# A change to a kernel

A Trainium2 kernel in Tile. Each change is traced through the code before it is run; then its result is given, and at the end why.

## The inputs

From the reference program:

~~~python
kernel_name = 'mk_prb_d2_jaxref_r4_18b752'
~~~

The reference program's inputs, by name, type and shape:

~~~text
L0_attn_x: float32 [8, 512, 256]
L0_attn_W_DKV: float32 [256, 64]
L0_attn_W_UK: float32 [64, 256]
L0_attn_W_UV: float32 [64, 256]
L0_attn_W_UQ: float32 [256, 256]
L0_attn_W_O: float32 [256, 256]
L0_ffn_w1_w: float32 [1024, 256]
L0_ffn_w1_s: float32 [1024]
L0_ffn_w2_w: float32 [1024, 256]
L0_ffn_w2_s: float32 [1024]
L0_ffn_h1_w: float32 [1024, 1024]
L0_ffn_h1_s: float32 [1024]
L0_ffn_h2_w: float32 [1024, 1024]
L0_ffn_h2_s: float32 [1024]
L0_ffn_w3_w: float32 [256, 1024]
L0_ffn_w3_s: float32 [256]
L1_attn_Wqkv: float32 [768, 256]
L1_attn_Wout: float32 [256, 256]
L1_attn_Wpos: float32 [16, 4]
L1_attn_coeffs: float32 [4, 101]
L1_ffn_controller: float32 [256, 16, 4]
L1_ffn_f1: float32 [256, 16, 4, 64]
L1_ffn_f2: float32 [16, 4, 64, 256]
L1_ffn_bias: float32 [16, 4, 64]
~~~

## The kernel

This version passes the check below. Parts that the changes do not touch are left out, as marked.

~~~python
from collections import deque
from contextlib import ExitStack
import numpy as np
import concourse.bass as bass
import concourse.tile as tile
from concourse import mybir
from concourse._compat import with_exitstack
from concourse.masks import make_identity
F32 = mybir.dt.float32
F32R = mybir.dt.float32r
I32 = mybir.dt.int32
BF16 = mybir.dt.bfloat16
AF = mybir.ActivationFunctionType
ALU = mybir.AluOpType
AX = mybir.AxisListType
PSUM = bass.MemoryType.PSUM
DRAM = bass.MemoryType.DRAM
P = 128
B, S, D = 8, 512, 256
NT = B * S // P
TPB = S // P
H, HD = 16, 16
LAT = 64
HID = 1024
NO = HID // P
NTAP, NFILT, RES = 101, 4, 128
ES, ESZ, NE = 64, 64, 16
SKEW = 896
BIG = 1e30
EPS = 1e-5
C_GM = 0
C_TIE = 8
C_REV = 24
C_CAUSAL = 152
C_AFTER = 664
C_ALL = 792
def shape_constants():
    p = np.arange(P)
    c = np.zeros((P, C_ALL), np.float32)
    c[:, C_GM : C_GM + 8] = (p // NE)[:, None] == np.arange(8)[None, :]
    c[:, C_TIE : C_TIE + NE] = np.float32(1e-6) * (np.arange(NE, dtype=np.float32) * np.float32(1.0 / (NE - 1)))
    c[:, C_REV : C_REV + P] = np.eye(P)[::-1]
    c[:, C_CAUSAL : C_CAUSAL + S] = np.where(np.arange(S)[None, :] - 384 > p[:, None], BIG, 0.0)
    c[:, C_AFTER : C_AFTER + P] = np.where(p[:, None] > p[None, :], BIG, 0.0)
    proto = np.arange(RES, dtype=np.float32) * np.float32(1.0 / (RES - 1))
    dist = np.abs(np.arange(2 * S - 1) - (S - 1)).astype(np.float32) / np.float32(S - 1)
    idx = np.clip(np.round(dist * np.float32(RES - 1)).astype(np.int32), 0, RES - 1)
    at = idx[None, :] - np.arange(NTAP)[:, None]
    ramp = np.zeros((NTAP, 2 * S), np.float32)
    ramp[:, : 2 * S - 1] = np.where(at >= 0, proto[np.maximum(at, 0)], 0.0)
    return c, ramp
@with_exitstack
def block_kernel(ctx: ExitStack, tc: tile.TileContext, a: dict, out: bass.AP):
    nc = tc.nc
    cpool = ctx.enter_context(tc.tile_pool(name="const", bufs=1))
    dram = ctx.enter_context(tc.tile_pool(name="dram", bufs=1, space=DRAM))
    turn = [0]
    def evacuate(dst, src):
        turn[0] ^= 1
        if turn[0]:
            nc.vector.tensor_copy(dst, src)
        else:
            nc.scalar.copy(dst, src)
    x = {}
    def fetch_x(pool, b, src):
        x[b] = pool.tile([P, TPB, D], F32, tag="x", name="x")
        nc.sync.dma_start(x[b], src[b * S : (b + 1) * S, :].rearrange("(t p) d -> p t d", p=P))
    def leave_x(b, dst):
        nc.sync.dma_start(dst[b * S : (b + 1) * S, :].rearrange("(t p) d -> p t d", p=P), x[b])
    x1d = dram.tile([B * S, D], F32, name="x1d")
    x2d = dram.tile([B * S, D], F32, name="x2d")
    xnd = dram.tile([B * P, 2 * S], F32, name="xnd")
    cst = cpool.tile([P, C_ALL], F32, name="cst")
    nc.scalar.dma_start(cst, a["cst"])
    ident = cpool.tile([P, P], F32, name="ident")
    make_identity(nc, ident)
    def load_k(pool, name, width, eng, k=D):
        t = pool.tile([P, k // P, width], F32, name=name)
        eng.dma_start(t, a[name].rearrange("(k p) n -> p k n", p=P))
        return t
    mv = cpool.tile([P, 2, NT, 2], F32, name="mv")
    rstd = cpool.tile([P, 2, NT], F32, name="rstd")
    def norm_stats(layer, b, pool):
        for _ in norm_steps(layer, b, pool):
            pass
    def norm_steps(layer, b, pool):
        for t in range(TPB):
            st = pool.tile([P, 6], F32, tag="bn", name="bn")
            nc.vector.bn_stats(st, x[b][:, t, :])
            nc.vector.bn_aggr(mv[:, layer, b * TPB + t, :], st)
        ve = pool.tile([P, TPB], F32, tag="ve", name="ve")
        nc.vector.tensor_scalar_add(ve, mv[:, layer, b * TPB : (b + 1) * TPB, 1], EPS)
        sd = pool.tile([P, TPB], F32, tag="sd", name="sd")
# ... lines 94 to 96 left out
        r0 = pool.tile([P, TPB], F32, tag="r0", name="r0")
        nc.vector.reciprocal(r0, sd)
        r2 = pool.tile([P, TPB], F32, tag="r2", name="r2")
# ... lines 100 to 103 left out
    def normalise(layer, b, t, dst):
        i = b * TPB + t
        nc.vector.tensor_scalar(
            dst, x[b][:, t, :], mv[:, layer, i, 0:1], rstd[:, layer, i : i + 1], ALU.subtract, ALU.mult
        )
    def transpose_tiles(srcs, dst, psum, tag):
        for _ in transpose_steps(srcs, dst, psum, tag, evacuate):
            pass
    def transpose_steps(srcs, dst, psum, tag, evacuate):
        for i in range(0, len(srcs), 2):
            ps = psum.tile([P, 2, 2, P], F32, tag=tag, name="xT_ps")
            for j in range(2):
                for d in range(2):
                    nc.tensor.transpose(ps[:, d, j, :], srcs[i + j][:, d * P : (d + 1) * P], ident)
            yield
            evacuate(
                dst[:, :, i * P : (i + 2) * P],
                ps.rearrange("p d j q -> p d (j q)"),
            )
            yield
    ROW_M = 96
    identb = cpool.tile([P, P], BF16, name="identb")
    nc.vector.tensor_copy(identb, ident)
    after = cpool.tile([P, P], BF16, name="after")
    nc.vector.tensor_copy(after, cst[:, C_AFTER : C_AFTER + P])
    def split(pool, ps, scale, dst):
        hi = pool.tile([P, S], F32R, tag="hi", name="hi")
        nc.scalar.activation(hi, ps, AF.Copy, scale=scale)
        lo = pool.tile([P, S], F32R, tag="lo", name="lo")
        nc.vector.scalar_tensor_tensor(lo, ps, scale, hi.bitcast(F32), ALU.mult, ALU.subtract)
        rows = dst.rearrange("(h l i) t -> l h i t", l=2, i=HD)
        for part, t in enumerate((hi, lo)):
            nc.sync.dma_start(rows[part], t.bitcast(F32))
    ORDERED = {mybir.EngineType.PE, mybir.EngineType.DVE, mybir.EngineType.Activation}
    class Attention:
        def __init__(self, st, causal, order, lag, stacks, bias_of, w_out, prep, done, cn_bufs):
            self.causal, self.order, self.lag, self.bias_of = causal, order, lag, bias_of
            self.w_out, self.prep, self.done = w_out, prep, done
            pool = lambda name, bufs, **k: st.enter_context(tc.tile_pool(name=name, bufs=bufs, **k))
            self.ps_s = pool("ps_s", 2, space=PSUM)
            self.ps_t = pool("ps_t", 3, space=PSUM)
            self.ps_c = pool("ps_c", 1, space=PSUM)
            self.ps_m = pool("ps_m", 2, space=PSUM)
            self.fixed = pool("stacks", 1)
            self.work = pool("aw", 2)
            self.pts = pool("pts", 10)
            self.prp = pool("prep", 2)
            self.cnp = pool("cn", cn_bufs)
            self.stacks = []
            for i in range(stacks):
                qs = self.fixed.tile([P, 4, S], F32R, name=f"qs{i}")
                ks = self.fixed.tile([P, 4, S], F32R, name=f"ks{i}")
                for t, v in ((qs, 0.0), (ks, -1.0)):
                    nc.gpsimd.memset(t[64:, :, :].bitcast(F32), 0.0)
                nc.gpsimd.memset(ks[ROW_M : ROW_M + 2, :, :].bitcast(F32), -1.0)
                self.stacks.append((qs, ks))
            self.vst = []
            for i in range(2 if causal else 1):
                v = self.fixed.tile([P, 4, TPB, 4, 2 * HD], F32, name=f"vst{i}")
                nc.gpsimd.memset(v, 1.0)
                self.vst.append(v)
            self.qd = {b: dram.tile([2 * D, S], F32, name=f"qd{int(causal)}{b}") for b in range(B)}
            self.kd = {b: dram.tile([2 * D, S], F32, name=f"kd{int(causal)}{b}") for b in range(B)}
            self.vd = {b: dram.tile([P, 4 * S], F32, name=f"vd{int(causal)}{b}") for b in range(B)}
            self.jobs = {}
            self.cn = {}
            self.tasks = deque()
        def keep_v(self, b, t, v_ps):
            nc.vector.tensor_copy(
                self.vst[b % len(self.vst)][:, :, t : t + 2, :, :HD].rearrange("p g j r e -> p j g r e"),
                v_ps.rearrange("p j (g r e) -> p j g r e", g=4, e=HD),
            )
        def leave_v(self, b):
            nc.sync.dma_start(self.vd[b], self.vst[b % len(self.vst)].rearrange("p g j r e -> p (g j r e)"))
        def load(self, t):
            if t >= len(self.order):
                return
            b, g = self.order[t]
            qs, ks = self.stacks[t % len(self.stacks)]
            rows = slice(g * 8 * HD, (g + 1) * 8 * HD)
            q = self.qd[b][rows, :].rearrange("(r p) t -> p r t", p=2 * HD)
            k = self.kd[b][rows, :].rearrange("(r p) t -> p r t", p=2 * HD)
            for i in range(2):
                nc.sync.dma_start(qs[32 * i : 32 * i + 32].bitcast(F32), q)
            nc.sync.dma_start(ks[0:32].bitcast(F32), k)
            nc.sync.dma_start(ks[32:48].bitcast(F32), k[16:32])
            nc.sync.dma_start(ks[48:64].bitcast(F32), k[0:16])
            v = self.work.tile([P, TPB, 4, 2 * HD], F32, tag="v", name="v", bufs=len(self.stacks))
            nc.sync.dma_start(v.rearrange("p j r e -> p (j r e)"), self.vd[b][:, g * S : (g + 1) * S])
            least = self.work.tile([P, TPB, 4], F32, tag="least", name="least", bufs=3)
            self.jobs[t] = {"qs": qs, "ks": ks, "v": v, "least": least, "p": {}}
        def first(self, s, r):
            t, c = divmod(s, 4)
            job = self.jobs[t]
            width = (c + 1) * P if self.causal else S
            n = max(width, 256)
            ps = self.ps_s.tile([P, S], F32, tag="s", name="s_ps")
            nc.tensor.matmul(
                ps[:, :n],
                lhsT=job["qs"][:ROW_M, r, c * P : (c + 1) * P],
                rhs=job["ks"][:ROW_M, r, :n],
                start=True,
                stop=True,
            )
            if self.causal:
                add = cst[:, C_CAUSAL + 384 - c * P : C_CAUSAL + S]
            else:
                add = self.bias_of(self.order[t][1], r, c)
            junk = self.work.tile([P, S], F32, tag="junk", name="junk")
            nc.vector.tensor_tensor_reduce(
                junk[:, :width], ps[:, :width], add, 1.0, 3e38, ALU.add, ALU.min, job["least"][:, c, r : r + 1]
            )
        def maxima(self, t):
            job = self.jobs[t]
            parts = self.work.tile([P, TPB, 2, 4], F32R, tag="parts", name="parts")
            nc.vector.tensor_copy(parts[:, :, 0, :], job["least"])
            nc.vector.tensor_tensor(parts[:, :, 1, :], job["least"], parts[:, :, 0, :].bitcast(F32), ALU.subtract)
            yield
            ps = self.ps_m.tile([8, S], F32, tag="m", name="m_ps")
            for c in range(TPB):
                nc.tensor.transpose(
                    ps[:, c * P : (c + 1) * P], parts[:, c].rearrange("p l r -> p (l r)").bitcast(F32), ident
                )
            yield True
            rows = self.work.tile([8, S], F32R, tag="rows", name="rows")
            nc.scalar.copy(rows, ps)
            for part in range(2):
                nc.sync.dma_start(
                    job["qs"][ROW_M + part : ROW_M + part + 1].bitcast(F32), rows[4 * part : 4 * part + 4, :].bitcast(F32)
                )
            yield
        def second(self, n, r):
            t, j = divmod(n, 4)
            job = self.jobs[t]
            lo = j * P if self.causal else 0
            base = min(lo, 256)
            ps = self.ps_t.tile([P, S], F32, tag="t", name="t_ps")
            nc.tensor.matmul(
                ps[:, base:],
                lhsT=job["ks"][:, r, j * P : (j + 1) * P],
                rhs=job["qs"][:, r, base:],
                start=True,
                stop=not self.causal,
            )
            pt = self.pts.tile([P, S], F32, tag="pt", name="pt")
            src = ps
            if self.causal:
                nc.tensor.matmul(ps[:, lo : lo + P], lhsT=identb, rhs=after, start=False, stop=True)
            else:
                nc.vector.tensor_tensor(pt, ps, self.bias_of(self.order[t][1], r, j), ALU.add)
                src = pt
            nc.scalar.activation(pt[:, lo:], src[:, lo:], AF.Exp, scale=-1.0)
            job["p"][j, r] = pt
        def weigh(self, n):
            t, j = divmod(n, 4)
            job = self.jobs[t]
            lo = j * P if self.causal else 0
            if j == 0:
                job["ctx"] = self.ps_c.tile([P, S], F32, tag="c", name="ctx_ps")
            for r in range(4):
                nc.tensor.matmul(
                    job["ctx"][32 * r : 32 * r + 32, lo:],
                    lhsT=job["v"][:, j, r, :],
                    rhs=job["p"].pop((j, r))[:, lo:],
                    start=(j == 0),
                    stop=(j == 3),
                )
        def finish(self, t):
            b, g = self.order[t]
            cx = self.work.tile([P, S], F32, tag="cx", name="cx")
            nc.scalar.copy(cx, self.jobs[t]["ctx"])
            del self.jobs[t]
            yield
            tp = self.ps_m.tile([P, TPB, P], F32, tag="m", name="tp_ps")
            for c in range(TPB):
                nc.tensor.transpose(tp[:, c, :], cx[:, c * P : (c + 1) * P], ident)
            yield True
            by_head = tp.rearrange("p c (r e) -> p c r e", e=2 * HD)
            inv = self.work.tile([P, TPB, 4], F32, tag="inv", name="inv")
            nc.vector.reciprocal(inv, by_head[:, :, :, HD])
            if b not in self.cn:
                self.cn[b] = self.cnp.tile([P, TPB, D], F32, tag="cn", name="cn")
            nc.vector.tensor_tensor(
                self.cn[b][:, :, g * 4 * HD : (g + 1) * 4 * HD].rearrange("p c (r e) -> p c r e", e=HD),
                by_head[:, :, :, :HD],
                inv.unsqueeze(3).to_broadcast([P, TPB, 4, HD]),
                ALU.mult,
            )
            yield
            if g < 3:
                return
            cn = self.cn.pop(b)
            cnT = self.work.tile([P, 2, S], F32, tag="cnT", name="cnT")
            for d in range(2):
                ps = self.ps_m.tile([P, S], F32, tag="m", name="ct_ps")
                for c in range(TPB):
                    nc.tensor.transpose(ps[:, c * P : (c + 1) * P], cn[:, c, d * P : (d + 1) * P], ident)
                yield True
                nc.scalar.copy(cnT[:, d, :], ps)
                yield
            for c in range(0, TPB, 2):
                ps = self.ps_m.tile([P, 2, D], F32, tag="m", name="o_ps")
                for i in range(2):
                    for d in range(2):
                        nc.tensor.matmul(
                            ps[:, i, :],
                            lhsT=cnT[:, d, (c + i) * P : (c + i + 1) * P],
                            rhs=self.w_out[:, d, :],
                            start=(d == 0),
                            stop=(d == 1),
                        )
                yield True
                nc.vector.tensor_add(x[b][:, c : c + 2, :], x[b][:, c : c + 2, :], ps)
                yield
            self.done(b)
        def run(self, extra):
            jobs = len(self.order)
            behind, urgent, held = deque(), deque(), [None]
            def advance(queue, n=1):
                for _ in range(n):
                    while queue:
                        try:
                            next(queue[0])
                            break
                        except StopIteration:
                            queue.popleft()
            def close():
                while held[0] or urgent or behind:
                    queue = held[0] or urgent or behind
                    try:
                        held[0] = queue if next(queue[0]) else None
                        return
                    except StopIteration:
                        queue.popleft()
                        held[0] = None
            for task in extra(-1):
                for _ in task:
                    pass
            self.load(0)
            for n in range(-self.lag, 4 * jobs + 1):
                s = n + self.lag
                if s < 4 * jobs and s % 4 == 0:
                    while self.tasks:
                        advance(self.tasks)
                    self.tasks.extend(extra(s // 4))
                if s < 4 * jobs and s % 4 == 2:
                    self.load(s // 4 + 1)
                for r in range(4):
                    if s < 4 * jobs:
                        self.first(s, r)
                    if 0 <= n < 4 * jobs:
                        self.second(n, r)
                    if r == 1 and 0 <= n - 1 < 4 * jobs:
                        self.weigh(n - 1)
                        if n % 4 == 0:
                            behind.append(self.finish(n // 4 - 1))
                    close()
                    advance(self.tasks)
                if s < 4 * jobs and s % 4 == 3:
                    urgent.append(self.maxima(s // 4))
            while behind or urgent:
                close()
    def project(pool, psum, tag, lhs_of, rhs_of, nk, n_chunks, keep):
        for m in range(n_chunks):
            ps = psum.tile([P, S], F32, tag=tag, name="proj_ps")
            for k in range(nk):
                nc.tensor.matmul(ps, lhsT=lhs_of(k, m), rhs=rhs_of(k), start=(k == 0), stop=(k == nk - 1))
            yield None
            keep(m, ps)
            yield None
    vbias = dram.tile([H, 2 * S], F32, name="vbias")
    with ExitStack() as layer0:
        wpool = layer0.enter_context(tc.tile_pool(name="ffw", bufs=1))
        scales = {}
        for name in ("s1", "s2", "sh1", "sh2"):
            scales[name] = wpool.tile([P, NO], F32, name=name)
            nc.gpsimd.dma_start(scales[name], a[name])
        s3 = wpool.tile([P, D], F32, name="s3")
        nc.gpsimd.dma_start(s3, a["s3"].partition_broadcast(P))
        ffw = (("w1T", D, HID), ("w2T", D, HID), ("h1T", HID, HID), ("h2T", HID, HID), ("w3T", HID, D))
        copied = {n: dram.tile([k, w], F32, name=f"{n}_c") for n, k, w in ffw}
        somed = dram.tile([P, 1], I32, name="somed")
        flag = wpool.tile([1, 1], I32, name="flag")
        def look_at_weights(pool):
            bits = pool.tile([P, HID], I32, name="bits")
            nc.vector.memset(bits, 0)
            for n, k, w in ffw:
                nc.gpsimd.dma_start(copied[n], a[n])
                rows = HID // w
                for r in range(0, k // P, rows):
                    st = pool.tile([P, rows, w], F32, tag="st", name="st", bufs=2)
                    nc.gpsimd.dma_start(st, a[n][r * P : (r + rows) * P, :].rearrange("(k p) n -> p k n", p=P))
                    yield
                    nc.vector.tensor_tensor(
                        bits, bits, st.rearrange("p k n -> p (k n)").bitcast(I32), ALU.bitwise_or
                    )
                    yield
            some = pool.tile([P, 1], I32, name="some")
            nc.vector.tensor_single_scalar(bits, bits, 4095, ALU.bitwise_and)
            nc.vector.tensor_reduce(some, bits, AX.X, ALU.max)
            nc.sync.dma_start(somed, some)
            row = pool.tile([1, P], I32, name="row")
            nc.sync.dma_start(row, somed.rearrange("p o -> o p"))
            nc.vector.tensor_reduce(flag, row, AX.X, ALU.max)
            yield
        with ExitStack() as st:
            qkvw = st.enter_context(tc.tile_pool(name="qkvw", bufs=1))
            wdkv = load_k(qkvw, "wdkv", LAT, nc.scalar)
            wuq = load_k(qkvw, "wuq", D, nc.scalar)
            wuk = qkvw.tile([LAT, D], F32, name="wuk")
            nc.scalar.dma_start(wuk, a["wuk"])
            wuv = qkvw.tile([LAT, D], F32, name="wuv")
            nc.scalar.dma_start(wuv, a["wuv"])
            wo = load_k(qkvw, "wo", D, nc.scalar)
            xpool = st.enter_context(tc.tile_pool(name="x0", bufs=4))
            sp = st.enter_context(tc.tile_pool(name="setup", bufs=1))
            looks = look_at_weights(sp)
            coef = sp.tile([NFILT, NTAP], F32, name="coef")
            nc.gpsimd.dma_start(coef, a["coeffs"])
            wpos = sp.tile([NFILT, H], F32, name="wpos")
            nc.gpsimd.dma_start(wpos, a["wposT"])
            def bias_by_distance():
                t_ps = att.ps_m.tile([NTAP, H], F32, tag="m", name="t_ps")
                nc.tensor.matmul(t_ps, lhsT=coef, rhs=wpos, start=True, stop=True)
                yield
                taps = sp.tile([NTAP, H], F32, name="taps")
                nc.vector.tensor_scalar_mul(taps, t_ps, -1.0)
                yield
                for i in range(2):
                    half = slice(i * S, (i + 1) * S)
                    ramp = sp.tile([NTAP, S], F32, tag="ramp", name="ramp")
                    nc.gpsimd.dma_start(ramp, a["ramp"][:, half])
                    vb_ps = att.ps_m.tile([H, S], F32, tag="m", name="vb_ps")
                    nc.tensor.matmul(vb_ps, lhsT=taps, rhs=ramp, start=True, stop=True)
                    yield
                    vb = sp.tile([H, S], F32, tag="vb", name="vb")
                    evacuate(vb, vb_ps)
                    nc.gpsimd.dma_start(vbias[:, half], vb)
                    yield
            def prep0(b):
                pool, psum = att.prp, att.ps_m
                fetch_x(xpool, b, a["x"])
                yield
                yield from norm_steps(0, b, pool)
                xn = [pool.tile([P, D], F32, tag="xn", name="xn", bufs=4) for _ in range(TPB)]
                for t in range(TPB):
                    normalise(0, b, t, xn[t])
                    if t % 2:
                        yield
                xnT = pool.tile([P, 2, S], F32, tag="xnT", name="xnT")
                for i in range(0, TPB, 2):
                    yield from transpose_steps(xn[i : i + 2], xnT[:, :, i * P : (i + 2) * P], psum, "m", evacuate)
                nc.sync.dma_start(xnd[b * P : (b + 1) * P, :], xnT.rearrange("p k n -> p (k n)"))
                c_ps = psum.tile([LAT, S], F32, tag="m", name="c_ps")
                for k in range(2):
                    nc.tensor.matmul(c_ps, lhsT=wdkv[:, k, :], rhs=xnT[:, k, :], start=(k == 0), stop=(k == 1))
                ckv = pool.tile([LAT, S], F32, tag="ckv", name="ckv")
                yield
                evacuate(ckv, c_ps)
                yield
                yield from project(
                    pool, psum, "m", lambda k, m: wuq[:, k, m * P : (m + 1) * P], lambda k: xnT[:, k, :], 2, 2,
                    lambda m, ps: split(pool, ps, -(HD**-0.5), att.qd[b][2 * m * P : 2 * (m + 1) * P, :]),
                )
                yield from project(
                    pool, psum, "m", lambda k, m: wuk[:, m * P : (m + 1) * P], lambda k: ckv, 1, 2,
                    lambda m, ps: split(pool, ps, 1.0, att.kd[b][2 * m * P : 2 * (m + 1) * P, :]),
                )
                for t in range(0, TPB, 2):
                    v_ps = psum.tile([P, 2, D], F32, tag="m", name="v_ps")
                    for j in range(2):
                        nc.tensor.matmul(
                            v_ps[:, j, :], lhsT=ckv[:, (t + j) * P : (t + j + 1) * P], rhs=wuv, start=True, stop=True
                        )
                    yield
                    att.keep_v(b, t, v_ps)
                    yield
                att.leave_v(b)
            def extra0(t):
                if t < 0:
                    return [prep0(0)]
                more = []
                if t % 4 == 0 and t // 4 + 1 < B:
                    more.append(prep0(t // 4 + 1))
                if t == 2:
                    more.append(bias_by_distance())
                if t % 4 in (2, 3):
                    more.append(next(looks, None) for _ in range(8))
                return more
            att = Attention(
                st, True, [(b, g) for b in range(B) for g in range(4)], 8, 4, None, wo, None, lambda b: leave_x(b, x1d), 2
            )
            with tc.manual_schedule(engines=ORDERED):
                att.run(extra0)
                for _ in looks:
                    pass
        def feed_forward(fast):
            WT = F32R if fast else F32
            with ExitStack() as st:
                wp = st.enter_context(tc.tile_pool(name="ffm", bufs=1))
                xin = st.enter_context(tc.tile_pool(name="ffx", bufs=2))
                hid = st.enter_context(tc.tile_pool(name="hid", bufs=2))
                tmp = st.enter_context(tc.tile_pool(name="fft", bufs=2))
                ps_f = st.enter_context(tc.tile_pool(name="ps_f", bufs=6, space=PSUM))
                ps_o = st.enter_context(tc.tile_pool(name="ps_o", bufs=2, space=PSUM))
                xT = {}
                def fetch(b):
                    xT[b] = xin.tile([P, 2, S], F32, tag="xT", name="xT")
                    nc.sync.dma_start(xT[b].rearrange("p k n -> p (k n)"), xnd[b * P : (b + 1) * P, :])
                    fetch_x(xin, b, x1d)
                fetch(0)
                ws = {}
                for n, k, w in ffw:
                    ws[n] = wp.tile([P, k // P, w], WT, name=f"{n}_m")
                    src = (copied[n] if fast else a[n]).rearrange("(k p) n -> p k n", p=P)
                    dst = ws[n].bitcast(F32) if fast else ws[n]
                    for q in range(0, k // P, 2):
                        nc.sync.dma_start(dst[:, q : q + 2, :], src[:, q : q + 2, :])
                def parts(t, k, value):
                    if not fast:
                        return
                    nc.vector.tensor_copy(t[0][:, k, :], value)
                    nc.vector.tensor_tensor(t[1][:, k, :], value, t[0][:, k, :].bitcast(F32), ALU.subtract)
                def hidden(n):
                    if fast:
                        return [hid.tile([P, n, S], F32R, tag=f"h{n}{i}", name=f"h{n}{i}") for i in range(2)]
                    return [hid.tile([P, n, S], F32, tag=f"h{n}", name=f"h{n}")]
                def product(ps, pairs):
                    for i, (l, r) in enumerate(pairs):
                        nc.tensor.matmul(ps, lhsT=l, rhs=r, start=(i == 0), stop=(i == len(pairs) - 1))
                for b in range(B):
# ... lines 535 to 543 left out
                    def place(t, o):
                        return tmp.tile([P, S], F32, tag="hf", name="hf") if fast else t[0][:, o, :]
                    for o in range(NO):
                        cols = slice(o * P, (o + 1) * P)
                        gate = ps_f.tile([P, S], F32, tag="f", name="gate")
                        product(gate, [(ws["w1T"][:, k, cols], p[:, k, :]) for k in range(2) for p in xs])
                        val = ps_f.tile([P, S], F32, tag="f", name="val")
                        product(val, [(ws["w2T"][:, k, cols], p[:, k, :]) for k in range(2) for p in xs])
                        sg = tmp.tile([P, S], F32, tag="sg", name="sg")
# ... lines 553 to 556 left out
                    for w, sc in (("h1T", "sh1"), ("h2T", "sh2")):
                        hb = hidden(NO)
                        for o in range(NO):
                            cols = slice(o * P, (o + 1) * P)
                            ps = ps_f.tile([P, S], F32, tag="f", name="hid_ps")
# ... lines 562 to 566 left out
                    for t in range(TPB):
                        rows = slice(t * P, (t + 1) * P)
                        ps = ps_o.tile([P, D], F32, tag="o", name="ffo")
                        product(ps, [(p[:, k, rows], ws["w3T"][:, k, :]) for k in range(NO) for p in ha])
                        y = tmp.tile([P, D], F32, tag="y", name="y")
# ... lines 572 to 580 left out
    x3d = dram.tile([B * S, D], F32, name="x3d")
    xn1d = dram.tile([B * S, D], F32, name="xn1d")
    with ExitStack() as st:
        lpool = st.enter_context(tc.tile_pool(name="l1", bufs=1))
        xpool = st.enter_context(tc.tile_pool(name="x1", bufs=2))
        bpool = st.enter_context(tc.tile_pool(name="bias", bufs=2))
        skp = st.enter_context(tc.tile_pool(name="skew", bufs=1))
# ... lines 588 to 590 left out
        def build_bias(g):
            bias[g] = []
            for r in range(4):
                h = 4 * g + r
                sk = skp.tile([P, SKEW], F32, tag="sk", name="sk")
                row = vbias[h : h + 1, 0:1]
                nc.sync.dma_start(sk, bass.AP(row.tensor, row.offset, [[1, P], [1, SKEW]]))
                t = bpool.tile([P, SKEW], F32, tag=f"bias{r}", name=f"bias{r}")
                bias[g].append(t)
                for i in range(2):
                    cols = slice(i * (SKEW // 2), (i + 1) * (SKEW // 2))
                    ps = att1.ps_m.tile([P, SKEW // 2], F32, tag="m", name="b_ps")
                    nc.tensor.matmul(ps, lhsT=cst[:, C_REV : C_REV + P], rhs=sk[:, cols], start=True, stop=True)
                    yield
                    nc.scalar.copy(t[:, cols], ps)
                    yield
        def prep1(b):
            pool, psum = att1.prp, att1.ps_m
            fetch_x(xpool, b, x2d)
            yield
            yield
            xn = pool.tile([P, TPB, D], F32, tag="xn", name="xn", bufs=1)
            for t in range(TPB):
                normalise(1, b, t, xn[:, t, :])
                if t % 2:
                    yield
            nc.sync.dma_start(xn1d[b * S : (b + 1) * S, :].rearrange("(t p) d -> p t d", p=P), xn)
            yield
            xt = pool.tile([P, 2, S], F32, tag="xt", name="xt", bufs=1)
            for i in range(0, TPB, 2):
                yield from transpose_steps(
                    [xn[:, i + j, :] for j in range(2)], xt[:, :, i * P : (i + 2) * P], psum, "m", nc.scalar.copy
                )
            for kind, dst, scale in ((0, att1.qd, -(HD**-0.5)), (1, att1.kd, 1.0)):
                yield from project(
                    pool,
                    psum,
                    "m",
                    lambda k, m: wqkv[:, k, kind * D + m * P : kind * D + (m + 1) * P],
                    lambda k: xt[:, k, :],
                    2,
                    2,
                    lambda m, ps: split(pool, ps, scale, dst[b][2 * m * P : 2 * (m + 1) * P, :]),
                )
            for t in range(0, TPB, 2):
                v_ps = psum.tile([P, 2, D], F32, tag="m", name="v_ps")
                for j in range(2):
                    for k in range(2):
                        nc.tensor.matmul(
                            v_ps[:, j, :],
                            lhsT=xt[:, k, (t + j) * P : (t + j + 1) * P],
                            rhs=wqkv[:, k, 2 * D : 3 * D],
                            start=(k == 0),
                            stop=(k == 1),
                        )
                yield
                att1.keep_v(b, t, v_ps)
                yield
            att1.leave_v(b)
        def extra1(t):
            if t < 0:
                return [prep1(0), build_bias(0), prep1(1)]
            more = []
            if t + 2 < B:
                more.append(prep1(t + 2))
            if t % B == 2 and t // B < 3:
                more.append(build_bias(t // B + 1))
            if t >= 3 * B - 1 and t < 4 * B - 1:
                fetch_x(xpool, t - (3 * B - 1), x2d)
            return more
        att1 = Attention(
            st,
            False,
            [(b, g) for g in range(4) for b in range(B)],
            6,
            3,
            lambda g, r, c: bias[g][r][:, (TPB - 1 - c) * P : (TPB - 1 - c) * P + S],
            wout,
            None,
            lambda b: leave_x(b, x3d),
            B,
        )
        with tc.manual_schedule(engines=ORDERED):
            att1.run(extra1)
    NG = 64
    TT = 8
    NQ = 4
    QS = ES // NQ
    with ExitStack() as st:
        fpool = st.enter_context(tc.tile_pool(name="experts", bufs=1))
        xpool = st.enter_context(tc.tile_pool(name="x", bufs=B))
        work = st.enter_context(tc.tile_pool(name="mw", bufs=2))
        one = st.enter_context(tc.tile_pool(name="mw1", bufs=1))
        ps_a = st.enter_context(tc.tile_pool(name="ps_a", bufs=2, space=PSUM))
        ps_b = st.enter_context(tc.tile_pool(name="ps_b", bufs=6, space=PSUM))
        ctrl = load_k(fpool, "ctrl", ES, nc.scalar)
        fbias = fpool.tile([P, ES // 2], F32, name="fbias")
        nc.scalar.dma_start(fbias, a["fbias"])
        f1, f2 = [], []
        for qd in range(NQ):
            t1 = fpool.tile([P, 2, QS * ESZ], F32, tag=f"f1_{qd}", name=f"f1_{qd}")
# ... lines 692 to 695 left out
            t2 = fpool.tile([P, QS // 2, D], F32, tag=f"f2_{qd}", name=f"f2_{qd}")
# ... lines 697 to 700 left out
        def tok(ch, tt):
            return ch * 2 + tt // TPB, tt % TPB
        def route(ch):
            perm_ps = ps_a.tile([P, TT, ES], F32, tag="a", name="perm_ps")
            for i in range(2):
                xt = one.tile([P, 2, S], F32, tag="xt", name="xt")
                transpose_tiles([xn1[2 * ch + i][:, t, :] for t in range(TPB)], xt, ps_a, "a")
                l_ps = ps_b.tile([ES, S], F32, tag="b", name="l_ps")
# ... lines 709 to 712 left out
                lg = work.tile([ES, S // NE, NE], F32, tag="lg", name="lg")
# ... lines 714 to 719 left out
                top = work.tile([ES, S // NE], F32, tag="top", name="top")
                nc.vector.tensor_reduce(top, lg, AX.X, ALU.max)
                won = work.tile([ES, S // NE, NE], F32, tag="won", name="won")
# ... lines 723 to 730 left out
            perm = work.tile([P, TT, ES], F32, tag="perm", name="perm")
            evacuate(perm, perm_ps)
            return perm
        def gather(ch, qd, perm):
            sel = work.tile([P, 2, QS, NG], F32, tag="sel", name="sel")
            permT = work.tile([P, TT, P], F32, tag="permT", name="permT")
            for t0 in range(0, TT, 4):
                pt_ps = ps_a.tile([P, 4, P], F32, tag="a", name="pmT_ps")
                for t1 in range(t0, t0 + 4, 2):
                    g_ps = ps_b.tile([P, 2, 2, P], F32, tag="b", name="g_ps")
                    for j in range(2):
                        tt = t1 + j
                        b, t = tok(ch, tt)
                        bd = work.tile([P, 8, QS], F32, tag="bd", name="bd", bufs=4)
# ... lines 745 to 766 left out
        def up(qd, sel):
            u_ps = ps_b.tile([P, QS // 2, NG], F32, tag="b", name="u_ps")
# ... lines 769 to 778 left out
            inner = work.tile([P, QS // 2, NG], F32, tag="inner", name="inner")
# ... lines 780 to 787 left out
        def combine(ch, qd, inner, permT):
            down = work.tile([P, 2, NG, QS], F32, tag="down", name="down")
            for d in range(2):
                d_ps = [ps_b.tile([P, QS // 2, NG], F32, tag="b", name="d_ps") for _ in range(2)]
# ... lines 792 to 805 left out
            for t1 in range(0, TT, 2):
                i_ps = ps_b.tile([P, 2, D], F32, tag="b", name="i_ps")
# ... lines 808 to 814 left out
                rows = work.tile([P, 2, D], F32, tag="rows", name="rows")
                evacuate(rows, i_ps)
                y_ps = ps_b.tile([P, 2, D], F32, tag="b", name="y_ps")
# ... lines 818 to 828 left out
        for b in range(B):
            xn1[b] = fpool.tile([P, TPB, D], F32, tag=f"xn{b}", name=f"xn1_{b}")
# ... lines 831 to 843 left out
def kernel(**inputs):
# ... lines 845 to 847 left out
    def columns(v):
        return v.reshape(-1, P).T
    cst, ramp = shape_constants()
# ... lines 851 to 880 left out
    for name, v in laid.items():
        v = np.ascontiguousarray(v)
        arrays[f"in_{name}"] = v
        args[name] = nc.dram_tensor(f"in_{name}", v.shape, mybir.dt.from_np(v.dtype), kind="ExternalInput").ap()
    out = nc.dram_tensor("out_0", (B * S, D), F32, kind="ExternalOutput").ap()
# ... lines 886 to 890 left out
~~~

## The check

Each version is built for the chip and then run in the instruction-level simulator with its race detector on. The run must end, and the outputs must be finite and agree with the reference within bounds. A version can fail by a data race, a semaphore race, a deadlock, NaN or inf, wrong values, a read of memory that it has not written, or a refusal by the build. The simulator fills memory that was never written with NaN and refuses most reads of bytes that still belong to an earlier tile. Tile gives a tile its slot at its first write; tiles of one tag take their slots in the order in which the code first writes them, while other ready work may be reordered; a deadlock over slots is found when the kernel is built.

## Change 1, to the kernel above

~~~diff
--- before.py
+++ after.py
@@ -32,8 +32,7 @@
 C_TIE = 8
 C_REV = 24
 C_CAUSAL = 152
-C_AFTER = 664
-C_ALL = 792
+C_ALL = 664
 def shape_constants():
     p = np.arange(P)
     c = np.zeros((P, C_ALL), np.float32)
@@ -41,7 +40,6 @@
     c[:, C_TIE : C_TIE + NE] = np.float32(1e-6) * (np.arange(NE, dtype=np.float32) * np.float32(1.0 / (NE - 1)))
     c[:, C_REV : C_REV + P] = np.eye(P)[::-1]
     c[:, C_CAUSAL : C_CAUSAL + S] = np.where(np.arange(S)[None, :] - 384 > p[:, None], BIG, 0.0)
-    c[:, C_AFTER : C_AFTER + P] = np.where(p[:, None] > p[None, :], BIG, 0.0)
     proto = np.arange(RES, dtype=np.float32) * np.float32(1.0 / (RES - 1))
     dist = np.abs(np.arange(2 * S - 1) - (S - 1)).astype(np.float32) / np.float32(S - 1)
     idx = np.clip(np.round(dist * np.float32(RES - 1)).astype(np.int32), 0, RES - 1)
@@ -122,10 +120,6 @@
             )
             yield
     ROW_M = 96
-    identb = cpool.tile([P, P], BF16, name="identb")
-    nc.vector.tensor_copy(identb, ident)
-    after = cpool.tile([P, P], BF16, name="after")
-    nc.vector.tensor_copy(after, cst[:, C_AFTER : C_AFTER + P])
     def split(pool, ps, scale, dst):
         hi = pool.tile([P, S], F32R, tag="hi", name="hi")
         nc.scalar.activation(hi, ps, AF.Copy, scale=scale)
@@ -134,11 +128,18 @@
         rows = dst.rearrange("(h l i) t -> l h i t", l=2, i=HD)
         for part, t in enumerate((hi, lo)):
             nc.sync.dma_start(rows[part], t.bitcast(F32))
-    ORDERED = {mybir.EngineType.PE, mybir.EngineType.DVE, mybir.EngineType.Activation}
+    ORDERED = {
+        mybir.EngineType.PE,
+        mybir.EngineType.DVE,
+        mybir.EngineType.Activation,
+        mybir.EngineType.Pool,
+        mybir.EngineType.SP,
+    }
     class Attention:
-        def __init__(self, st, causal, order, lag, stacks, bias_of, w_out, prep, done, cn_bufs):
+        def __init__(self, st, causal, order, lag, stacks, bias_of, w_out, fetch, done, cn_bufs):
+            self.late = 3 if causal else 1
             self.causal, self.order, self.lag, self.bias_of = causal, order, lag, bias_of
-            self.w_out, self.prep, self.done = w_out, prep, done
+            self.w_out, self.fetch, self.done = w_out, fetch, done
             pool = lambda name, bufs, **k: st.enter_context(tc.tile_pool(name=name, bufs=bufs, **k))
             self.ps_s = pool("ps_s", 2, space=PSUM)
             self.ps_t = pool("ps_t", 3, space=PSUM)
@@ -146,28 +147,30 @@
             self.ps_m = pool("ps_m", 2, space=PSUM)
             self.fixed = pool("stacks", 1)
             self.work = pool("aw", 2)
-            self.pts = pool("pts", 10)
+            self.pts = pool("pts", 3)
             self.prp = pool("prep", 2)
             self.cnp = pool("cn", cn_bufs)
             self.stacks = []
             for i in range(stacks):
                 qs = self.fixed.tile([P, 4, S], F32R, name=f"qs{i}")
                 ks = self.fixed.tile([P, 4, S], F32R, name=f"ks{i}")
-                for t, v in ((qs, 0.0), (ks, -1.0)):
-                    nc.gpsimd.memset(t[64:, :, :].bitcast(F32), 0.0)
-                nc.gpsimd.memset(ks[ROW_M : ROW_M + 2, :, :].bitcast(F32), -1.0)
                 self.stacks.append((qs, ks))
             self.vst = []
             for i in range(2 if causal else 1):
-                v = self.fixed.tile([P, 4, TPB, 4, 2 * HD], F32, name=f"vst{i}")
-                nc.gpsimd.memset(v, 1.0)
-                self.vst.append(v)
+                self.vst.append(self.fixed.tile([P, 4, TPB, 4, 2 * HD], F32, name=f"vst{i}"))
             self.qd = {b: dram.tile([2 * D, S], F32, name=f"qd{int(causal)}{b}") for b in range(B)}
             self.kd = {b: dram.tile([2 * D, S], F32, name=f"kd{int(causal)}{b}") for b in range(B)}
             self.vd = {b: dram.tile([P, 4 * S], F32, name=f"vd{int(causal)}{b}") for b in range(B)}
             self.jobs = {}
             self.cn = {}
             self.tasks = deque()
+        def clear(self, i):
+            qs, ks = self.stacks[i]
+            nc.gpsimd.memset(qs[64:, :, :].bitcast(F32), 0.0)
+            nc.gpsimd.memset(ks[64:, :, :].bitcast(F32), 0.0)
+            nc.gpsimd.memset(ks[ROW_M : ROW_M + 2, :, :].bitcast(F32), -1.0)
+            if i < len(self.vst):
+                nc.gpsimd.memset(self.vst[i], 1.0)
         def keep_v(self, b, t, v_ps):
             nc.vector.tensor_copy(
                 self.vst[b % len(self.vst)][:, :, t : t + 2, :, :HD].rearrange("p g j r e -> p j g r e"),
@@ -179,6 +182,8 @@
             if t >= len(self.order):
                 return
             b, g = self.order[t]
+            if 0 < t < len(self.stacks):
+                self.clear(t)
             qs, ks = self.stacks[t % len(self.stacks)]
             rows = slice(g * 8 * HD, (g + 1) * 8 * HD)
             q = self.qd[b][rows, :].rearrange("(r p) t -> p r t", p=2 * HD)
@@ -188,7 +193,7 @@
             nc.sync.dma_start(ks[0:32].bitcast(F32), k)
             nc.sync.dma_start(ks[32:48].bitcast(F32), k[16:32])
             nc.sync.dma_start(ks[48:64].bitcast(F32), k[0:16])
-            v = self.work.tile([P, TPB, 4, 2 * HD], F32, tag="v", name="v", bufs=len(self.stacks))
+            v = self.work.tile([P, TPB, 4, 2 * HD], F32, tag="v", name="v", bufs=len(self.stacks) + 1)
             nc.sync.dma_start(v.rearrange("p j r e -> p (j r e)"), self.vd[b][:, g * S : (g + 1) * S])
             least = self.work.tile([P, TPB, 4], F32, tag="least", name="least", bufs=3)
             self.jobs[t] = {"qs": qs, "ks": ks, "v": v, "least": least, "p": {}}
@@ -197,7 +202,12 @@
             job = self.jobs[t]
             width = (c + 1) * P if self.causal else S
             n = max(width, 256)
-            ps = self.ps_s.tile([P, S], F32, tag="s", name="s_ps")
+            if n == 256:
+                if r % 2 == 0:
+                    job["s"] = self.ps_s.tile([P, S], F32, tag="s", name="s_ps")
+                ps = job["s"][:, r % 2 * n : r % 2 * n + n]
+            else:
+                ps = self.ps_s.tile([P, S], F32, tag="s", name="s_ps")
             nc.tensor.matmul(
                 ps[:, :n],
                 lhsT=job["qs"][:ROW_M, r, c * P : (c + 1) * P],
@@ -237,23 +247,43 @@
             job = self.jobs[t]
             lo = j * P if self.causal else 0
             base = min(lo, 256)
-            ps = self.ps_t.tile([P, S], F32, tag="t", name="t_ps")
+            if r == 0:
+                job["p"][j] = self.pts.tile([P, 4, S], F32, tag="pt", name="pt")
+            pt = job["p"][j]
+            pair = base == 256
+            if not pair or r % 2 == 0:
+                job["t"] = self.ps_t.tile([P, S], F32, tag="t", name="t_ps")
+            ps = job["t"]
+            at = 256 * (1 - r % 2) if pair else 0
             nc.tensor.matmul(
-                ps[:, base:],
+                ps[:, base - at : S - at],
                 lhsT=job["ks"][:, r, j * P : (j + 1) * P],
                 rhs=job["qs"][:, r, base:],
                 start=True,
-                stop=not self.causal,
+                stop=True,
             )
-            pt = self.pts.tile([P, S], F32, tag="pt", name="pt")
-            src = ps
-            if self.causal:
-                nc.tensor.matmul(ps[:, lo : lo + P], lhsT=identb, rhs=after, start=False, stop=True)
-            else:
-                nc.vector.tensor_tensor(pt, ps, self.bias_of(self.order[t][1], r, j), ALU.add)
-                src = pt
-            nc.scalar.activation(pt[:, lo:], src[:, lo:], AF.Exp, scale=-1.0)
-            job["p"][j, r] = pt
+            if not self.causal:
+                nc.vector.tensor_tensor(pt[:, r, :], ps, self.bias_of(self.order[t][1], r, j), ALU.add)
+                nc.scalar.activation(pt[:, r, :], pt[:, r, :], AF.Exp, scale=-1.0)
+            elif not pair:
+                nc.scalar.activation(pt[:, r, lo:], ps[:, lo:], AF.Exp, scale=-1.0)
+            elif r % 2:
+                nc.scalar.activation(
+                    pt[:, r - 1 : r + 1, lo:],
+                    ps.rearrange("p (r q) -> p r q", r=2)[:, :, lo - 256 :],
+                    AF.Exp,
+                    scale=-1.0,
+                )
+            if self.causal and r == 3:
+                nc.gpsimd.affine_select(
+                    out=pt[:, :, lo : lo + P],
+                    in_=pt[:, :, lo : lo + P],
+                    pattern=[[0, 4], [1, P]],
+                    compare_op=ALU.is_ge,
+                    fill=0.0,
+                    base=0,
+                    channel_multiplier=-1,
+                )
         def weigh(self, n):
             t, j = divmod(n, 4)
             job = self.jobs[t]
@@ -264,12 +294,14 @@
                 nc.tensor.matmul(
                     job["ctx"][32 * r : 32 * r + 32, lo:],
                     lhsT=job["v"][:, j, r, :],
-                    rhs=job["p"].pop((j, r))[:, lo:],
+                    rhs=job["p"][j][:, r, lo:],
                     start=(j == 0),
                     stop=(j == 3),
                 )
         def finish(self, t):
             b, g = self.order[t]
+            if g == 3 and self.fetch is not None:
+                self.fetch(b)
             cx = self.work.tile([P, S], F32, tag="cx", name="cx")
             nc.scalar.copy(cx, self.jobs[t]["ctx"])
             del self.jobs[t]
@@ -293,7 +325,7 @@
             if g < 3:
                 return
             cn = self.cn.pop(b)
-            cnT = self.work.tile([P, 2, S], F32, tag="cnT", name="cnT")
+            cnT = self.work.tile([P, 2, S], F32, tag="cnT", name="cnT", bufs=1)
             for d in range(2):
                 ps = self.ps_m.tile([P, S], F32, tag="m", name="ct_ps")
                 for c in range(TPB):
@@ -336,6 +368,7 @@
                     except StopIteration:
                         queue.popleft()
                         held[0] = None
+            self.clear(0)
             for task in extra(-1):
                 for _ in task:
                     pass
@@ -353,7 +386,7 @@
                         self.first(s, r)
                     if 0 <= n < 4 * jobs:
                         self.second(n, r)
-                    if r == 1 and 0 <= n - 1 < 4 * jobs:
+                    if r == self.late and 0 <= n - 1 < 4 * jobs:
                         self.weigh(n - 1)
                         if n % 4 == 0:
                             behind.append(self.finish(n // 4 - 1))
@@ -387,23 +420,25 @@
         def look_at_weights(pool):
             bits = pool.tile([P, HID], I32, name="bits")
             nc.vector.memset(bits, 0)
+            behind = None
             for n, k, w in ffw:
-                nc.gpsimd.dma_start(copied[n], a[n])
+                nc.sync.dma_start(copied[n], a[n])
                 rows = HID // w
                 for r in range(0, k // P, rows):
                     st = pool.tile([P, rows, w], F32, tag="st", name="st", bufs=2)
-                    nc.gpsimd.dma_start(st, a[n][r * P : (r + rows) * P, :].rearrange("(k p) n -> p k n", p=P))
+                    nc.sync.dma_start(st, a[n][r * P : (r + rows) * P, :].rearrange("(k p) n -> p k n", p=P))
+                    if behind is not None:
+                        nc.vector.tensor_tensor(bits, bits, behind, ALU.bitwise_or)
+                    behind = st.rearrange("p k n -> p (k n)").bitcast(I32)
                     yield
-                    nc.vector.tensor_tensor(
-                        bits, bits, st.rearrange("p k n -> p (k n)").bitcast(I32), ALU.bitwise_or
-                    )
-                    yield
+            nc.vector.tensor_tensor(bits, bits, behind, ALU.bitwise_or)
             some = pool.tile([P, 1], I32, name="some")
             nc.vector.tensor_single_scalar(bits, bits, 4095, ALU.bitwise_and)
             nc.vector.tensor_reduce(some, bits, AX.X, ALU.max)
             nc.sync.dma_start(somed, some)
             row = pool.tile([1, P], I32, name="row")
             nc.sync.dma_start(row, somed.rearrange("p o -> o p"))
+            yield
             nc.vector.tensor_reduce(flag, row, AX.X, ALU.max)
             yield
         with ExitStack() as st:
@@ -415,7 +450,7 @@
             wuv = qkvw.tile([LAT, D], F32, name="wuv")
             nc.scalar.dma_start(wuv, a["wuv"])
             wo = load_k(qkvw, "wo", D, nc.scalar)
-            xpool = st.enter_context(tc.tile_pool(name="x0", bufs=4))
+            xpool = st.enter_context(tc.tile_pool(name="x0", bufs=3))
             sp = st.enter_context(tc.tile_pool(name="setup", bufs=1))
             looks = look_at_weights(sp)
             coef = sp.tile([NFILT, NTAP], F32, name="coef")
@@ -487,8 +522,8 @@
                     more.append(prep0(t // 4 + 1))
                 if t == 2:
                     more.append(bias_by_distance())
-                if t % 4 in (2, 3):
-                    more.append(next(looks, None) for _ in range(8))
+                if t % 4:
+                    more.append(next(looks, None) for _ in range(1 + (t > 16)))
                 return more
             att = Attention(
                 st, True, [(b, g) for b in range(B) for g in range(4)], 8, 4, None, wo, None, lambda b: leave_x(b, x1d), 2
@@ -496,7 +531,7 @@
             with tc.manual_schedule(engines=ORDERED):
                 att.run(extra0)
                 for _ in looks:
-                    pass
+                    raise RuntimeError("weights left unseen")
         def feed_forward(fast):
             WT = F32R if fast else F32
             with ExitStack() as st:
@@ -655,8 +690,6 @@
                 more.append(prep1(t + 2))
             if t % B == 2 and t // B < 3:
                 more.append(build_bias(t // B + 1))
-            if t >= 3 * B - 1 and t < 4 * B - 1:
-                fetch_x(xpool, t - (3 * B - 1), x2d)
             return more
         att1 = Attention(
             st,
@@ -666,7 +699,7 @@
             3,
             lambda g, r, c: bias[g][r][:, (TPB - 1 - c) * P : (TPB - 1 - c) * P + S],
             wout,
-            None,
+            lambda b: fetch_x(xpool, b, x2d),
             lambda b: leave_x(b, x3d),
             B,
         )
~~~

### Trace

1. Hunks in order.
   - C_AFTER is dropped and C_ALL becomes 664. `identb` and `after` are removed.
   - ORDERED gains Pool and SP.
   - `prep` becomes `fetch`, and `late` is new.
   - `pts` goes from 10 tiles of [P,S] to 3 of [P,4,S].
   - The memsets move into `clear(i)`, called from `run` and `load`.
   - Tag `v` gets one more buffer.
   - `first` packs two r into one `s` bank. `second` packs two r into one `t` bank, and `affine_select` replaces the mask matmul.
   - `weigh` indexes `job["p"][j]`. `finish` fetches x. `cnT` has bufs=1.
   - The DMAs of `look_at_weights` move to SP and its yields change. `x0` drops to 3 buffers.
   - The looks quota changes, and leftover looks raise an error. `extra1` loses its fetch.

2. Constants. The last use in `first` is `C_CAUSAL + 384 - c * P : C_CAUSAL + S`, which ends at 152+512 = 664 = C_ALL. The printed readers of `identb` and `after` are removed together with them.

3. `first` pairs. For causal c=0 and c=1, n=256: r=0 takes columns 0:256 and r=1 takes 256:512 of one [P,512] fp32 bank; r=2 allocates again. Does the PE write half 1 while VectorE reads half 0? Both accesses are on one tile, and Tile orders same-bank accesses of two engines. Each matmul is a complete group, so clearing the bank's written bits loses no sum; the Trainium skill's PSUM page says `first_mm` clears bits and not data. Non-causal n=512 takes the old path.

4. `second` pairs. base is 0, 128, 256, 256 for j=0..3. For j=2, even r has at=256 and writes `ps[:, 0:256]`; odd r has at=0 and writes 256:512. Both sides are 256 wide. For j=3 the ACT read is `[:, :, 128:]`, 2×128, into `pt[:, r-1:r+1, 384:]`, also 2×128. For j=1 the matmul covers 128:512 and ACT reads 128:512. Nothing unwritten is read.

5. Mask. Does `affine_select` keep the right side? The value is -p + q, kept where it is >= 0. The old `after` added BIG where p > q, and exp(-BIG) is 0. The same set is zeroed. The output is SBUF fp32, legal for GpSimd, and partitions map to themselves, so no other core's partitions are read. At r=3 all four r have been exponentiated, in both the paired and unpaired cases. Before the select a masked entry is exp(score - max of allowed keys). Overflow would need a gap above about 88; the normalised x and the HD**-0.5 scale make that unlikely, though the projection weights are not printed.

6. `pts` slots under in-order queues. Tile n is first written in step n (after its matmul) and needs the slot of n-3. `weigh(n-3)` is issued in step n-2. With late=3, n and n-1 are live, so 3 suffices.

7. `ctx` has one slot. Is the copy of job t issued before the next `weigh` with j=0? Causal: `weigh(4t+3)` is issued at n=4t+4, r=3. `maxima` was queued at the end of n=4t+3 (s=n+8) and takes closes r=0,1,2. The r=3 close meets its StopIteration and falls through to `finish`, which issues the copy. The next ctx is written at n=4t+5, r=3. The previous `finish` takes at most 12 calls: 1 at n=4t, then 4, 4 and 3, so it ends at n=4t+3, r=2. That is sufficient. Non-causal: `weigh` is at r=1 and maxima run at n%4==2, so the copy is issued in the same r=1 close. The 12 calls end at n=4t+7.

8. PSUM tag `m` has 2 slots. `close` holds at most one through `yield True`, and the task stream has one open at a time. No third tile opens.

9. Stacks and v. Causal `load(t+4)` is at s=4t+14, and the last weigh of t is at s=4t+12. Non-causal `load(t+3)` is at the head of s=4t+10, while the last weigh of t is in that same s at r=1. Three v slots would make the ordered SP queue wait on a later instruction; there are now 4. The stack's last `second` is at s=4t+9, earlier. `least` has 3 slots: its first write for t+3 is at s=4t+12, and maxima(t) is over by then.

10. `clear`. Stack 0 is cleared before `extra(-1)`. Stacks 1, 2 and 3 are cleared inside their first `load`, before the DMAs. Could `clear(1)` overwrite kept V in `vst[1]`? It is issued at s=2, after 8 task advances. prep0(1) needs 1 (fetch) + 2 + 4 + 2 + 4 + 4 yields before `keep_v`, apart from norm_steps (partly left out), so 17 at least. The clear comes first. Non-causal has one vst, cleared by `clear(0)`. Rows 64:128 of qs and ks are all filled before `second` reads 128 rows.

11. x tiles. Layer 0: x[b+3] is fetched at s=16b+32. finish for (b,3) starts at s=16b+24, r=3, and makes its 12th call at s=16b+27, r=2, issuing `leave_x`. Three buffers hold. Layer 1: the fetch sits in the first step of a g==3 finish, and finishes run one after another, so one tile is live out of 2; the preps are over long before. The fetch precedes the `tensor_add`. Attention 0 passes None for `fetch`, which is tested.

12. `cnT` with bufs=1: all its readers are issued in its own finish before the next one starts. This closes.

13. Looks. Tiles: 2+2+8+8+2 = 22 yields, plus 2 = 24. Calls offered: t=1..15 without multiples of 4 give 12, and t=17..31 without multiples of 4 give 12×2 = 24, total 36. The generator is exhausted, so no RuntimeError is raised. The slot of `st` i+1 needs the read of st i-1, issued in trip i. The final OR takes tile 22. `row` is read after its DMA under tracked dependencies.

14. Other ordered waits. The `sk`, `ramp` and `vb` single slots each wait on readers issued earlier. build_bias(g+1) starts at s=32g+8, after the last use of bias g-1 at s=32g+5. No wait points forward.

15. Space, bytes per partition. Layer 1:
   - const 3936, weights 8192 (from the shapes used; their lines are left out), x 8192, bias 28672, skew 3584
   - stacks 49152, vst 8192, v 8192
   - least 192, junk 4096, parts 256, rows 4096, cx 4096, inv 128, cnT 4096
   - pts 24576, prep 16384, cn 32768

   The sum is 208800 against about 212,800 (about 208 KiB), about 4,000 spare. Layer 0: const, ffw and qkvw 11752, x 12288, setup 17440, stacks and vst 81920, aw 27200, pts 24576, prep about 24776, cn 8192, total about 208144. It fits too. PSUM stays at 2+3+1+2 = 8 banks.

16. Weighing. No fault was found. The riskiest new behaviour is SP and Pool in program order with tight slots, above all the layer 1 `v` load ahead of its job's last weigh, closed by `bufs=len(self.stacks) + 1`, and the single `ctx` slot, closed by the count in step 7. The remaining doubt is the narrow SBUF margin and possible overflow before the select. The forecast is a pass.

Verdict before the run: it passes the check (chance of passing: 85 in 100).

### Result

The version passed the check.

## Why change 1 passed

A near version deadlocked:

~~~text
DeadlockException: Deadlock detected!
Tile x_18626 (needed by I-18627, InstDMACopy from kernel.py::65) is waiting for a slot of tag 'x' (without tag= or offset=, a tile's tag is its name) of pool 'x1' (bufs=2); all of that tag's slots are held by x_18264, x_18445.
If the tiles on a line above must be live at the same time, raise bufs= for their tag or give some of them another tag.
  line 919, in kernel: with tile.TileContext(nc) as tc:
~~~

From that version to this one:

~~~diff
--- before.py
+++ after.py
@@ -137,8 +137,8 @@
     }
     class Attention:
-        def __init__(self, st, causal, order, lag, stacks, bias_of, w_out, prep, done, cn_bufs):
+        def __init__(self, st, causal, order, lag, stacks, bias_of, w_out, fetch, done, cn_bufs):
             self.late = 3 if causal else 1
             self.causal, self.order, self.lag, self.bias_of = causal, order, lag, bias_of
-            self.w_out, self.prep, self.done = w_out, prep, done
+            self.w_out, self.fetch, self.done = w_out, fetch, done
             pool = lambda name, bufs, **k: st.enter_context(tc.tile_pool(name=name, bufs=bufs, **k))
             self.ps_s = pool("ps_s", 2, space=PSUM)
@@ -301,4 +301,6 @@
         def finish(self, t):
             b, g = self.order[t]
+            if g == 3 and self.fetch is not None:
+                self.fetch(b)
             cx = self.work.tile([P, S], F32, tag="cx", name="cx")
             nc.scalar.copy(cx, self.jobs[t]["ctx"])
@@ -689,6 +691,4 @@
             if t % B == 2 and t // B < 3:
                 more.append(build_bias(t // B + 1))
-            if t >= 3 * B - 1 and t < 4 * B - 1:
-                fetch_x(xpool, t - (3 * B - 1), x2d)
             return more
         att1 = Attention(
@@ -700,5 +700,5 @@
             lambda g, r, c: bias[g][r][:, (TPB - 1 - c) * P : (TPB - 1 - c) * P + S],
             wout,
-            None,
+            lambda b: fetch_x(xpool, b, x2d),
             lambda b: leave_x(b, x3d),
             B,
~~~

The easiest place to break is tag `x` of pool `x1`: two slots, with SP now in `ORDERED`. A fetch waiting for a slot also blocks every later SP instruction, including the `leave_x` that would free it.

Here `finish` opens with `if g == 3 and self.fetch is not None: self.fetch(b)`. Entries of `behind` run one after another, and each g==3 entry ends in `self.done(b)`, which is `leave_x(b, x3d)`. So x[b-1] has its store issued before x[b] is fetched, and no fetch waits on a later SP instruction.

The near version fetched x[t-23] from `extra1(t)`, at s=4t. That places x[0], x[1] and x[2] at s=92, 96 and 100. Job 24, which uses x[0], has its last weigh and first finish step at n=100, s=106, and reaches `leave_x` at n=103, s=109. The third fetch therefore stands ahead of the store that frees its slot.

The message names that shape: `x_18626` waits while `x_18264` and `x_18445` hold both slots. They are likely x[2], x[0] and x[1]; the message does not map ids to batches. The deciding rule comes from the code (`bufs=2`, SP in `ORDERED`) and the message.

On a chip. No chip run of this version is shown, and a pass in the simulator leaves that open.

The trace in hindsight. The forecast was right. Step 11 decided it: the layer 1 fetch sits in the first step of a g==3 finish, and finishes run in sequence. It did not contrast the earlier placement.

Step 15 says "const, ffw and qkvw 11752" and "setup 17440"; the printed shapes give 3936+1156+6656 = 11748 and 17432. The layer still fits. Other counts recompute: 12 finish calls, 24 yields against 36 offered, 208800 bytes in layer 1.

The pass settles for these inputs and the simulator the narrow space margin and the exponentials taken before the select. Weight sizes in step 15 rested partly on left-out lines; the overflow remark in step 5 was a guess about unprinted weights.

To carry over. When a DMA queue is put in program order, place each tile's fetch after the store on that queue that frees its slot: for tiles whose last reader is such a store, count the fetches of them issued before the first such store against `bufs`.
